# A change to a kernel

A Trainium2 kernel in raw Bass. Each change is traced through the code before it is run; then its result is given, and at the end why.

## The inputs

From the reference program:

~~~python
kernel_name = 'mk_gnn_preln_d4_gnn_r8_39b5a3'
~~~

The reference program's inputs, by name, type and shape:

~~~text
x: float32 [6250, 128]
src: int32 [106250]
dst: int32 [106250]
edge_attr_128: float32 [106250, 128]
edge_attr_128_n2: float32 [106250, 128]
edge_weight: float32 [106250]
L0_gnn_Wl1: float32 [128, 128]
L0_gnn_bl1: float32 [128]
L0_gnn_Wr1: float32 [128, 128]
L0_gnn_br1: float32 [128]
L0_gnn_att1: float32 [8, 16]
L0_gnn_bias1: float32 [128]
L0_gnn_Wl2: float32 [128, 64]
L0_gnn_bl2: float32 [64]
L0_gnn_Wr2: float32 [128, 64]
L0_gnn_br2: float32 [64]
L0_gnn_att2: float32 [1, 64]
L0_gnn_bias2: float32 [64]
L0_gnn_Wlin: float32 [64, 128]
L0_gnn_blin: float32 [128]
L1_gnn_W: float32 [128, 128]
L1_gnn_b: float32 [128]
L1_gnn_ln_gamma: float32 [128]
L1_gnn_ln_beta: float32 [128]
L2_gnn_W1: float32 [128, 128]
L2_gnn_b1: float32 [128]
L2_gnn_W2: float32 [128, 128]
L2_gnn_b2: float32 [128]
L2_gnn_g1: float32 [128]
L2_gnn_be1: float32 [128]
L2_gnn_W3: float32 [128, 128]
L2_gnn_b3: float32 [128]
L2_gnn_g2: float32 [128]
L2_gnn_be2: float32 [128]
L3_gnn_W_init: float32 [128, 128]
L3_gnn_W1: float32 [128, 128]
L3_gnn_b1: float32 [128]
L3_gnn_W2: float32 [128, 128]
L3_gnn_b2: float32 [128]
L3_gnn_W3: float32 [128, 128]
L3_gnn_b3: float32 [128]
~~~

## The kernel

This version passes the check below. Parts that the changes do not touch are left out, as marked.

~~~python
from contextlib import ExitStack
import numpy as np
import concourse.bass as bass
from concourse import mybir
ALU = mybir.AluOpType
ACT = mybir.ActivationFunctionType
F32 = mybir.dt.float32
I32 = mybir.dt.int32
BF16 = mybir.dt.bfloat16
AX_X = mybir.AxisListType.X
DVE = mybir.EngineType.DVE
PE = mybir.EngineType.PE
SP = mybir.EngineType.SP
P = 128
N, D, E = 6250, 128, 106250
NB = -(-N // P)
NPAD = NB * P
LAST = N - (NB - 1) * P
FRONT = P
TAIL = 2 * P
GT = 4
RING = 4
SORT_T = -(-E // P)
TILES = -(-((E + NB * (P - 1)) // P) // (GT * RING)) * GT * RING
GROUPS = TILES // GT
TCOL = -(-TILES // P)
TTAB = TCOL * P
BIG = 1e30
EPS = 1e-5
H1, C1, C2 = 8, 16, 64
SLOPE = 0.2
NCH = 7
WMAX = D + 2 * H1 + 2
EP, EC = 125, E // 125
class Sems:
    SOFT = ("gathered", "windows", "scattered")
    def __init__(self, nc, most=32):
        self.nc, self.names = nc, {}
        self.pool = [nc.alloc_semaphore(f"pool{i}") for i in range(most)]
# ... lines 40 to 42 left out
    def __call__(self, name):
        if name not in self.names:
            soft = name.startswith(self.SOFT)
            self.names[name] = self.nc.alloc_semaphore(f"{name}_{self.nc.next_id()}") if soft else self.free.pop(0)
        return self.names[name]
    def end_stage(self):
        self.nc.all_engine_barrier(sems_to_clear=self.ids)
        self.names, self.free = {}, list(self.pool)
class Chain:
    def __init__(self, sem, base=0, settle=None):
        self.sem, self.n, self.settle = sem, base, settle
    def run(self, eng, ins_of, by=1):
        wait(eng, self.sem, self.n)
        if self.settle:
            self.settle(eng)
        ins_of().then_inc(self.sem, by)
        self.n = self.n + by
def wait(eng, sem, value):
    if not (isinstance(value, int) and value <= 0):
        eng.wait_ge(sem, value)
def pipeline(nc, pieces):
    most = max(late for _, late in pieces)
    first = -(-(most + RING) // RING) * RING
    def step(turn, u):
        for piece, late in pieces:
            slot = (u - late) % RING
            own = turn + (u - late - slot) // RING
            q = own * RING + slot
            if isinstance(q, int) and not 0 <= q < GROUPS:
                continue
            piece(q, slot, own)
    for t in range(first):
        step(t // RING, t % RING)
    with nc.Fori(first // RING, GROUPS // RING) as turn:
        for u in range(RING):
            step(turn, u)
    for t in range(GROUPS, GROUPS + most):
        step(t // RING, t % RING)
def gnn(nc, A, out):
    S = Sems(nc)
    ve, ac, pe, po, sp = nc.vector, nc.scalar, nc.tensor, nc.gpsimd, nc.sync
    with ExitStack() as ctx:
        def sb(name, shape, dt=F32):
            return ctx.enter_context(nc.sbuf_tensor(name, shape, dt))
        def dram(name, shape, dt=F32):
            return nc.dram_tensor(name, shape, dt).ap()
        ident = sb("ident", [P, P])
        iota_row = sb("iota_row", [P, P])
        iota_col = sb("iota_col", [P, 1])
        ones = sb("ones", [P, P])
        real = sb("real", [P, P])
        before = sb("before", [P, P])
        X = sb("X", [P, NB, D])
        BUF = [sb(f"BUF{i}", [P, NB, D]) for i in range(3)]
        ACC = sb("ACC", [P, NB * WMAX])
        LOCAL = sb("LOCAL", [P, TTAB])
        NEWSEG = sb("NEWSEG", [P, TTAB])
        WEIGHT = sb("WEIGHT", [P, TTAB])
        SRC = sb("SRC", [P, TTAB], I32)
        BLOCK = sb("BLOCK", [1, TTAB], I32)
        START = sb("START", [1, TTAB], I32)
        FLAG = sb("FLAG", [1, 4], I32)
        G = sb("G", [P, RING, GT, D + H1])
        IDX = sb("IDX", [P, RING, GT], I32)
        OH = sb("OH", [P, 2, GT, P])
        st = [sb(f"st{i}", [P, NB * H1]) for i in range(5)]
        dinv_guarded = sb("dinv_guarded", [P, NB])
        dinv = sb("dinv", [P, NB])
        bias = sb("bias", [P, D])
        gain = sb("gain", [P, D])
        att = sb("att", [P, D])
        wmat = sb("wmat", [P, D])
# ... lines 115 to 118 left out
        table = dram("table", [NPAD, D])
        table2 = dram("table2", [NPAD, C2])
        open_d = dram("open_pen", [TTAB * P], BF16)
        close_d = dram("close_pen", [TTAB * P], BF16)
# ... lines 123 to 125 left out
        def psum(stack, name, shape):
            named[0] += 1
            return stack.enter_context(nc.psum_tensor(f"{name}_{named[0]}", shape, F32))
        chain = [None]
        def begin():
            chain[0] = Chain(S("chain"))
        def go(eng, f, by=1):
            chain[0].run(eng, f, by=by)
        def load(dst, src):
            go(sp, lambda: sp.dma_start(dst, src), by=16)
        def end():
            sp.wait_ge(chain[0].sem, chain[0].n)
            S.end_stage()
        def spread(row, width):
            return row.rearrange("(a n) -> a n", a=1).broadcast_to([P, width])
        def settle(eng, name):
            eng.sem_inc(S(f"settled_{name}"), 1)
        def wide(a, n=NB):
            return a.unsqueeze(1).broadcast_to([P, n, a.shape[1]])
        def tall(a, width=D):
            return a.unsqueeze(2).broadcast_to([P, a.shape[1], width])
        def constants():
# ... lines 148 to 200 left out
        def counting_sort():
            NA = NB + 1
# ... lines 203 to 222 left out
                def looped(body, steps, start):
                    with nc.Fori(0, SORT_T) as k:
                        c = Chain(lap, k * steps + start, lambda eng: settle(eng, "sync") if eng is sp else None)
                        body(k, c)
                    return start + SORT_T * steps
# ... lines 228 to 230 left out
                def count(k, c):
                    digits(k, c)
                    c.run(pe, lambda: pe.matmul(pa[:, 0:NA], oh_b, oh_a, start=True, stop=True))
                    c.run(ve, lambda: ve.tensor_tensor(where, where, pa[:, 0:NA], ALU.add))
# ... lines 235 to 284 left out
        def tile_tables():
# ... lines 286 to 369 left out
            end()
        def norm(src, dst, eps=EPS):
            mean, var = st[0][:, 0:NB], st[1][:, 0:NB]
            sq = ACC[:, 0:NB * D].rearrange("p (b d) -> p b d", b=NB)
            go(ve, lambda: ve.tensor_reduce(mean, src, AX_X, ALU.add))
            go(ve, lambda: ve.tensor_scalar(mean, mean, 1.0 / D, None, ALU.mult))
            go(ve, lambda: ve.tensor_tensor(dst, src, tall(mean), ALU.subtract))
            go(ve, lambda: ve.tensor_tensor(sq, dst, dst, ALU.mult))
            go(ve, lambda: ve.tensor_reduce(var, sq, AX_X, ALU.add))
            go(ve, lambda: ve.tensor_scalar(var, var, 1.0 / D, eps, ALU.mult, ALU.add))
            inv_sqrt(var, var)
            go(ve, lambda: ve.tensor_tensor(dst, dst, tall(var), ALU.mult))
        def inv_sqrt(dst, src):
            w = src.shape[1]
            y, t = st[4][:, 0:w], st[4][:, w:2 * w]
            go(ve, lambda: ve.reciprocal(y, src))
            go(ac, lambda: ac.activation(y, y, ACT.Sqrt))
            go(ve, lambda: ve.tensor_tensor(t, y, y, ALU.mult))
            go(ve, lambda: ve.tensor_tensor(t, t, src, ALU.mult))
            go(ve, lambda: ve.tensor_scalar(t, t, -0.5, 1.5, ALU.mult, ALU.add))
            go(ve, lambda: ve.tensor_tensor(dst, y, t, ALU.mult))
        def relu(a):
            go(ve, lambda: ve.tensor_scalar(a, a, 0.0, None, ALU.max))
        def elu(a, tmp):
            go(ve, lambda: ve.tensor_scalar(tmp, a, 0.0, None, ALU.min))
            go(ac, lambda: ac.activation(tmp, tmp, ACT.Exp))
            go(ve, lambda: ve.tensor_scalar(a, a, 0.0, -1.0, ALU.max, ALU.add))
            go(ve, lambda: ve.tensor_tensor(a, a, tmp, ALU.add))
        def dense(src, weight, dst, K=D, M=D, bias_of=None):
            load(wmat[0:K, 0:M], weight)
            if bias_of is not None:
                load(bias[:, 0:M], spread(bias_of, M))
            end()
            turned, copied, product, moved = S("turned"), S("copied"), S("product"), S("moved")
            room = G[:, :, :, :].rearrange("p r t d -> p (r t d)")
            tT = room[:, 0:NCH * P]
            chunk = room[:, NCH * P:NCH * (P + K)].rearrange("p (b k) -> p b k", b=NCH)
            staged = S("staged")
            with ExitStack() as ps:
                tp = psum(ps, "tp", [P, 1024])
                yp = psum(ps, "yp", [P, 8, P])
                pe.sem_inc(turned, 1)
                pe.sem_inc(product, 1)
                ve.sem_inc(moved, 1)
                with nc.Fori(0, NB // NCH) as c:
                    po.wait_ge(turned, c + 1)
                    po.tensor_copy(chunk, src[:, bass.ds(c * NCH, NCH), :]).then_inc(staged, 1)
                    pe.wait_ge(staged, c + 1)
                    settle(pe, "tensor")
                    for j in range(NCH):
                        m = pe.transpose(tp[0:K, j * P:(j + 1) * P], chunk[:, j, :], ident[:, :])
                    m.then_inc(turned, 1)
                    ac.wait_ge(turned, c + 2)
                    ac.wait_ge(product, c + 1)
                    ac.activation(tT[0:K, 0:NCH * P], tp[0:K, 0:NCH * P], ACT.Copy).then_inc(copied, 1)
                    pe.wait_ge(copied, c + 1)
                    pe.wait_ge(moved, c + 1)
                    for j in range(NCH):
                        m = pe.matmul(yp[:, j, 0:M], tT[0:K, j * P:(j + 1) * P], wmat[0:K, 0:M],
                                      start=True, stop=True)
                    m.then_inc(product, 1)
                    ve.wait_ge(product, c + 2)
                    to = dst[:, bass.ds(c * NCH, NCH), :]
                    if bias_of is not None:
                        ve.tensor_tensor(to, yp[:, 0:NCH, 0:M], wide(bias[:, 0:M], NCH), ALU.add).then_inc(moved, 1)
                    else:
                        ve.tensor_copy(to, yp[:, 0:NCH, 0:M]).then_inc(moved, 1)
                ve.wait_ge(moved, NB // NCH + 1)
            S.end_stage()
            begin()
        def store_table(tab, src):
            load(tab.rearrange("(b p) d -> p b d", p=P), src)
        def blocks_of(engine, q):
            return nc.values_load_multi_w_load_instructions(
                BLOCK[0:1, bass.ds(q * GT, GT)], engines=(engine,), min_val=0, max_val=NB - 1,
                skip_runtime_bounds_check_because="a tile's block is a count of blocks, less one")[1]
        def ring(W, H):
            whole = G[:, :, :, :].rearrange("p r t d -> p r (t d)")[:, :, 0:GT * (W + H)]
            return whole, whole[:, :, 0:GT * W].rearrange("p r (t w) -> p r t w", t=GT), whole[:, :, GT * W:]
        def gather_pieces(tab, rows, width, read, kept=None):
            def copy_index(q, slot, turn):
                wait(ac, S(f"gathered{slot}"), 16 * GT * turn)
                ac.activation(IDX[:, slot, :], SRC[:, bass.ds(q * GT, GT)], ACT.Copy).then_inc(S("indexed"), 1)
            def gather(q, slot, turn):
                po.wait_ge(S("indexed"), q + 1)
                wait(po, S(read), q - RING + 1)
                if kept:
                    wait(po, S(f"{kept}{slot}"), 16 * turn)
                settle(po, "pool")
                for j in range(GT):
# ... lines 460 to 463 left out
        def gathered(eng, slot, turn):
            eng.wait_ge(S(f"gathered{slot}"), 16 * GT * (turn + 1))
        def one_hot(tile, k, j, weighted=False):
            if weighted:
                return ve.tensor_scalar(tile[:, j, :], iota_row[:, :], LOCAL[:, bass.ds(k + j, 1)],
                                        WEIGHT[:, bass.ds(k + j, 1)], ALU.is_equal, ALU.mult)
            return ve.tensor_scalar(tile[:, j, :], iota_row[:, :], LOCAL[:, bass.ds(k + j, 1)], None, ALU.is_equal)
        class Adder:
            def __init__(self, acc, sums, width, ready):
                self.acc, self.sums, self.width, self.ready = acc, sums, width, ready
            def start(self, q, slot):
                ve.wait_ge(S(self.ready), q + 1)
                self.q, self.from_ = q, self.sums[slot % 2]
                self.blocks = blocks_of(DVE, q)
            def tile(self, j):
                wait(ve, S("added"), self.q * GT + j)
                at = self.acc[:, bass.ds(self.blocks[j], 1), :].rearrange("p a d -> p (a d)")
                ve.tensor_tensor(at, at, self.from_[:, j, 0:self.width], ALU.add).then_inc(S("added"), 1)
        def interleave(*lists):
            for n in range(max(map(len, lists))):
                for calls in lists:
                    if n < len(calls):
                        calls[n]()
        def gcn_pass(acc):
            with ExitStack() as ps:
                sums = [psum(ps, f"sums{i}", [P, GT, P]) for i in range(2)]
                copy_index, gather = gather_pieces(table, G, D, "g_free")
                adder = Adder(acc, sums, D, "g_free")
                def products(q, slot, turn):
                    pe.wait_ge(S("hot"), q + 1)
                    gathered(pe, slot, turn)
                    wait(pe, S("added"), (q - 1) * GT)
                    for j in range(GT):
                        m = pe.matmul(sums[slot % 2][:, j, :], OH[:, slot % 2, j, :], G[:, slot, j, 0:D],
                                      start=True, stop=True)
                    m.then_inc(S("g_free"), 1)
                def hots(q, slot, turn):
                    wait(ve, S("g_free"), q - 1)
                    for j in range(GT):
                        m = one_hot(OH[:, slot % 2], q * GT, j, True)
                    m.then_inc(S("hot"), 1)
                def add(q, slot, turn):
                    adder.start(q, slot)
                    for j in range(GT):
                        adder.tile(j)
                pipeline(nc, [(copy_index, 0), (gather, 0), (hots, 0), (products, 0), (add, 1)])
                ve.wait_ge(S("added"), GROUPS * GT)
            S.end_stage()
        def pair_pass(acc):
            rooms = BUF[2][:, :, :].rearrange("p b d -> p (b d)")
            PAIR = rooms[:, 0:8 * GT * P].rearrange("p (r t d) -> p r t d", r=4, t=GT)
            EAT = rooms[:, 8 * GT * P:10 * GT * P].rearrange("p (r t d) -> p r t d", r=2, t=GT)
            V = rooms[:, 10 * GT * P:12 * GT * P].rearrange("p (r t d) -> p r t d", r=2, t=GT)
            unsorted = nc.values_load(FLAG[0:1, 0:1], engines=(SP,), min_val=0, max_val=1,
                                      skip_runtime_bounds_check_because="it is a minimum with 1")
            with ExitStack() as ps:
# ... lines 520 to 530 left out
                    def rows(pairs):
                        for j in range(GT):
                            sp.dma_start(PAIR[:, slot, j, :], pairs[bass.ds(at[j], P), :]
                                         ).then_inc(S(f"pair{slot}"), 16)
# ... lines 535 to 545 left out
                def copy_attr(q, slot, turn):
                    h = slot % 2
                    ac.wait_ge(S("attr_turned"), q + 1)
                    wait(ac, S("pre_done"), q - 1)
                    ac.activation(EAT[:, h], turned[h][:, :, :], ACT.Copy).then_inc(S("attr_copied"), 1)
# ... lines 551 to 562 left out
                    ve.tensor_tensor(V[:, h], pre[h][:, :, :], G[:, slot, :, 0:D], ALU.add).then_inc(S("summed"), 1)
                def gelu(q, slot, turn):
                    ac.wait_ge(S("summed"), q + 1)
                    ac.activation(V[:, slot % 2], V[:, slot % 2], ACT.Gelu).then_inc(S("gelu"), 1)
                def times_base(q, slot, turn):
                    h = slot % 2
                    ve.wait_ge(S("gelu"), q + 1)
                    ve.wait_ge(S(f"pair{slot}"), 16 * GT * (turn + 1))
                    ve.tensor_tensor(V[:, h], V[:, h], PAIR[:, slot, :, D:2 * D], ALU.mult).then_inc(S("based"), 1)
                def hots(q, slot, turn):
                    wait(ve, S("v_free"), q - 1)
                    for j in range(GT):
                        m = one_hot(OH[:, slot % 2], q * GT, j)
                    m.then_inc(S("hot"), 1)
                def products(q, slot, turn):
                    h = slot % 2
                    pe.wait_ge(S("hot"), q + 1)
                    pe.wait_ge(S("based"), q + 1)
                    wait(pe, S("added"), (q - 1) * GT)
                    for j in range(GT):
                        m = pe.matmul(sums[h][:, j, :], OH[:, h, j, :], V[:, h, j, :], start=True, stop=True)
                    m.then_inc(S("v_free"), 1)
                def add(q, slot, turn):
                    adder.start(q, slot)
                    for j in range(GT):
                        adder.tile(j)
# ... lines 589 to 593 left out
        def gat_logits(tab, XR, H, C):
            W = H * C
            Z = BUF[2][:, 0:2 * GT, 0:W].rearrange("p (r t) d -> p r t d", r=2)
            OHT = BUF[2][:, 2 * GT:4 * GT, :].rearrange("p (r t) d -> p r t d", r=2)
            TH = GT * H
            LROW = BUF[2][0:TH, 4 * GT:4 * GT + 2, :]
# ... lines 600 to 602 left out
            with ExitStack() as ps:
# ... lines 604 to 613 left out
                def copy_hots(q, slot, turn):
                    ac.wait_ge(S("turned"), q + 1)
                    wait(ac, S("picked"), q - 1)
                    ac.activation(OHT[:, slot % 2], turned[slot % 2][:, :, :], ACT.Copy).then_inc(S("oht"), 1)
# ... lines 618 to 634 left out
                    def leaky():
                        ve.wait_ge(S("z"), q + 1)
                        ve.scalar_tensor_tensor(z, z, SLOPE, z, ALU.mult, ALU.max).then_inc(S("leaky"), 1)
                    def weigh():
                        ve.wait_ge(S("leaky"), q + 1)
                        ve.tensor_tensor(z, z, att_g, ALU.mult).then_inc(S("weighed"), 1)
                    def reduce():
                        ve.wait_ge(S("weighed"), q + 1)
                        ve.tensor_reduce(LOGIT[:, slot, :].rearrange("p (t h) -> p t h", h=H), z.rearrange("p t (h c) -> p t h c", h=H), AX_X,
                                         ALU.add).then_inc(S("logit"), 1)
                    return [add, leaky, weigh, reduce]
                waiting = []
                def hots(q, slot, turn):
                    wait(ve, S("turned"), q - 1)
                    def hot(j):
                        m = one_hot(OH[:, slot % 2], q * GT, j)
                        if j == GT - 1:
                            m.then_inc(S("hot"), 1)
                    interleave(waiting.pop() if waiting else [], [lambda j=j: hot(j) for j in range(GT)])
                def logits(q, slot, turn):
                    waiting.append(logit_steps(q, slot, turn))
                    if isinstance(q, int) and q >= GROUPS - 2:
                        interleave(waiting.pop())
                def turn_logits(q, slot, turn):
                    pe.wait_ge(S("logit"), q + 1)
                    wait(pe, S("lcopied"), q - 1)
                    m = pe.matmul(lrow[slot % 2][0:TH, 0:P], LOGIT[:, slot, :], ident[:, :], start=True, stop=True)
                    m.then_inc(S("lrow"), 1)
                def copy_rows(q, slot, turn):
                    ac.wait_ge(S("lrow"), q + 1)
                    wait(ac, S(f"stored{slot % 2}"), 16 * (turn * (RING // 2) + slot // 2))
                    ac.activation(LROW[:, slot % 2, :], lrow[slot % 2][0:TH, 0:P], ACT.Copy).then_inc(S("lcopied"), 1)
                def keep(q, slot, turn):
                    sp.wait_ge(S("logit"), q + 1)
                    settle(sp, "sync")
                    sp.dma_start(kept_d[bass.ds(q, 1), :, 0:GT * (W + H)].rearrange("a p w -> p (a w)"),
                                 whole[:, slot, :]).then_inc(S(f"kept{slot}"), 16)
                def store_rows(q, slot, turn):
                    sp.wait_ge(S("lcopied"), q + 1)
                    settle(sp, "sync")
                    sp.dma_start(by_group[bass.ds(q, 1)].rearrange("g a e -> (g a) e"), LROW[:, slot % 2, :]
                                 ).then_inc(S(f"stored{slot % 2}"), 16)
                pipeline(nc, [(copy_index, 0), (gather, 0), (logits, 2), (hots, 0), (keep, 2), (turn_logits, 2),
                              (turn_hots, 0), (copy_hots, 0), (pick, 0), (copy_rows, 2), (store_rows, 2)])
                for s in range(RING):
                    sp.wait_ge(S(f"kept{s}"), 16 * (GROUPS // RING))
                for s in range(2):
                    sp.wait_ge(S(f"stored{s}"), 16 * (GROUPS // 2))
            S.end_stage()
        def edge_max(H):
            chunks = P // H
            L = TILES * H
            run = ACC[:, 0:L]
            pens = BUF[2][:, :, :].rearrange("p b d -> p (b d)").bitcast(BF16)[:, 0:L]
            ends = st[0]
            row = st[1]
            begin()
            if H == 1:
                in_dram = [head_d[0:P * L].rearrange("(c n) -> c n", c=chunks)]
                on_chip = [run]
            else:
                assert L % P == 0
                rows_of = head_d[0:P * L].rearrange("(c t h e) -> h c t e", c=chunks, h=H, e=P)
                in_dram = [rows_of[h] for h in range(H)]
                on_chip = [run[h * chunks:(h + 1) * chunks].rearrange("p (t e) -> p t e", e=P) for h in range(H)]
            for h in range(H):
                load(on_chip[h], in_dram[h])
            def direction(pen_d, flip):
                for h in range(H):
                    load(pens[h * chunks:(h + 1) * chunks, :], pen_d[0:TILES * P].rearrange("(c n) -> c n", c=chunks))
                data, pen = (run[:, ::-1], pens[:, ::-1]) if flip else (run, pens)
                last = run[:, 0:1] if flip else run[:, L - 1:L]
                go(ve, lambda: ve.tensor_tensor_scan(data, pen, data, -BIG, ALU.add, ALU.max))
                go(ve, lambda: ve.tensor_reduce(ends[:, 1:2], pen, AX_X, ALU.min))
                go(ve, lambda: ve.tensor_copy(ends[:, 0:1], last))
                value, penalty = row[0:1, 0:P], row[0:1, P:2 * P]
                state, carry = row[0:1, 2 * P:3 * P], st[2][0:1, 0:P]
                with ExitStack() as ps:
                    lines = psum(ps, "lines", [P, 3 * P])
                    for n in range(2):
                        go(pe, lambda: pe.matmul(lines[0:1, n * P:(n + 1) * P], ends[:, n:n + 1], ident[:, :],
                                                 start=True, stop=True))
                    go(ve, lambda: ve.tensor_copy(row[0:1, 0:2 * P], lines[0:1, 0:2 * P]))
                    start = chunks - 1 if flip else 0
                    first = [r.rearrange("a (h c) -> a h c", h=H)[:, :, start] for r in (penalty, carry)]
                    go(ve, lambda: ve.memset(first[0], -BIG))
                    turn = (lambda r: r[:, ::-1]) if flip else (lambda r: r)
                    go(ve, lambda: ve.tensor_tensor_scan(turn(state), turn(penalty), turn(value), -BIG,
                                                         ALU.add, ALU.max))
                    if flip:
                        go(ve, lambda: ve.tensor_copy(carry[:, 0:P - 1], state[:, 1:P]))
                    else:
                        go(ve, lambda: ve.tensor_copy(carry[:, 1:P], state[:, 0:P - 1]))
                    go(ve, lambda: ve.memset(first[1], -BIG))
                    go(pe, lambda: pe.matmul(lines[:, 2 * P:2 * P + 1], carry, ones[0:1, 0:1], start=True, stop=True))
                    go(ve, lambda: ve.tensor_copy(ends[:, 2:3], lines[:, 2 * P:2 * P + 1]))
                go(ve, lambda: ve.tensor_tensor_scan(data, pen, data, ends[:, 2:3], ALU.add, ALU.max))
            direction(open_d, False)
            direction(close_d, True)
            for h in range(H):
                load(in_dram[h], on_chip[h])
            end()
        def gat_sums(acc, H, C):
            W = H * C
            WA = W + 2 * H + 2
            RHS = BUF[2][:, :, :].rearrange("p b d -> p (b d)")[:, 0:2 * GT * WA].rearrange(
                "p (r t w) -> p r t w", r=2, t=GT)
            at = -(-2 * GT * WA // P)
            TH = GT * H
            MX = BUF[2][0:TH, at:at + RING, :]
            DIF = BUF[2][:, at + RING:at + RING + 2, 0:TH].rearrange("p r (t h) -> p r t h", h=H)
            by_group = head_d[0:H * TILES * P].rearrange("(g a e) -> g a e", a=TH, e=P)
            whole, R, LOGIT = ring(W, H)
            with ExitStack() as ps:
# ... lines 749 to 751 left out
                def fetch(q, slot, turn):
                    wait(sp, S("rows"), q - RING + 1)
                    settle(sp, "sync")
                    sp.dma_start(whole[:, slot, :], kept_d[bass.ds(q, 1), :, 0:GT * (W + H)]
                                 .rearrange("a p w -> p (a w)")).then_inc(S(f"got{slot}"), 16)
                    wait(sp, S("mcol"), q - RING + 1)
                    settle(sp, "sync")
                    sp.dma_start(MX[:, slot, :], by_group[bass.ds(q, 1)].rearrange("g a e -> (g a) e")).then_inc(S(f"max{slot}"), 16)
                def turn_max(q, slot, turn):
                    pe.wait_ge(S(f"max{slot}"), 16 * (turn + 1))
                    wait(pe, S("mfirst"), q - 1)
                    m = pe.matmul(mcol[slot % 2][:, 0:TH], MX[:, slot, :], ident[0:TH, 0:TH], start=True, stop=True)
                    m.then_inc(S("mcol"), 1)
                def hots(q, slot, turn):
                    wait(ac, S("summed"), q - 1)
                    for j in range(GT):
                        ac.activation(OH[:, slot % 2, j, :], iota_row[:, :], ACT.Abs, scale=-1.0,
                                      bias=LOCAL[:, bass.ds(q * GT + j, 1)]).then_inc(S("gap"), 1)
                    ac.wait_ge(S("gap"), (q + 1) * GT)
                    ac.activation(OH[:, slot % 2], OH[:, slot % 2], ACT.Relu, scale=-1.0, bias=1.0
                                  ).then_inc(S("hot"), 1)
                def less_max(q, slot, turn):
                    h = slot % 2
                    ve.wait_ge(S("mcol"), q + 1)
                    ve.wait_ge(S(f"got{slot}"), 16 * (turn + 1))
                    wait(ve, S("exp"), q - 1)
                    wait(ve, S("summed"), q - 1)
                    ve.tensor_tensor(DIF[:, h], LOGIT[:, slot, :].rearrange("p (t h) -> p t h", h=H), mcol[h][:, 0:TH].rearrange("p (t h) -> p t h", h=H), ALU.subtract
                                     ).then_inc(S("dif"), 1)
                def first_max(q, slot, turn):
                    h = slot % 2
                    ve.tensor_tensor(RHS[:, h, :, W + H:W + 2 * H], mcol[h][:, 0:TH].rearrange("p (t h) -> p t h", h=H),
                                     NEWSEG[:, bass.ds(q * GT, GT)].unsqueeze(2).broadcast_to([P, GT, H]), ALU.mult
                                     ).then_inc(S("mfirst"), 1)
                def exps(q, slot, turn):
                    h = slot % 2
                    ac.wait_ge(S("dif"), q + 1)
                    ac.activation(RHS[:, h, :, W:W + H], DIF[:, h], ACT.Exp).then_inc(S("exp"), 1)
                    ac.activation(RHS[:, h, :, W + 2 * H], NEWSEG[:, bass.ds(q * GT, GT)], ACT.Copy
                                  ).then_inc(S("extra"), 1)
                    ac.activation(RHS[:, h, :, W + 2 * H + 1], WEIGHT[:, bass.ds(q * GT, GT)], ACT.Copy
                                  ).then_inc(S("extra"), 1)
                def rows(q, slot, turn):
                    h = slot % 2
                    ve.wait_ge(S("exp"), q + 1)
                    ve.tensor_tensor(RHS[:, h, :, 0:W].rearrange("p t (h c) -> p t h c", h=H),
                                     R[:, slot, :, 0:W].rearrange("p t (h c) -> p t h c", h=H),
                                     RHS[:, h, :, W:W + H].unsqueeze(3).broadcast_to([P, GT, H, C]), ALU.mult
                                     ).then_inc(S("rows"), 1)
                def products(q, slot, turn):
                    h = slot % 2
                    pe.wait_ge(S("hot"), q + 1)
                    pe.wait_ge(S("rows"), q + 1)
                    pe.wait_ge(S("mfirst"), q + 1)
                    pe.wait_ge(S("extra"), 2 * (q + 1))
                    wait(pe, S("added"), (q - 1) * GT)
                    for j in range(GT):
                        m = pe.matmul(sums[h][:, j, 0:WA], OH[:, h, j, :], RHS[:, h, j, :], start=True, stop=True)
                    m.then_inc(S("summed"), 1)
                order = []
                def ve_step(piece):
                    def keep_for_later(q, slot, turn):
                        order.append((piece, q, slot, turn))
                    return keep_for_later
                def add(q, slot, turn):
                    adder.start(q, slot)
                    work = [lambda f=f, a=a: f(*a) for f, *a in order]
                    order.clear()
                    interleave([lambda j=j: adder.tile(j) for j in range(GT)], work)
                def flush(q, slot, turn):
                    for f, *a in order:
                        f(*a)
                    order.clear()
                pipeline(nc, [(fetch, 0), (turn_max, 1), (ve_step(less_max), 1), (ve_step(first_max), 1),
                              (ve_step(rows), 2), (add, 4), (flush, 0), (exps, 1), (hots, 1), (products, 3)])
                ve.wait_ge(S("added"), GROUPS * GT)
            S.end_stage()
        def gat_layer(src, name, H, C, K, tab, XL, XR, dst):
            W = H * C
            WA = W + 2 * H + 2
            dense(src, A[f"L0_gnn_Wr{name}"], XR, K, W, A[f"L0_gnn_br{name}"])
            dense(src, A[f"L0_gnn_Wl{name}"], XL, K, W, A[f"L0_gnn_bl{name}"])
            store_table(tab, XL)
            load(att[:, 0:W], spread(A[f"L0_gnn_att{name}"].rearrange("h c -> (h c)"), W))
            acc = ACC[:, 0:NB * WA].rearrange("p (b w) -> p b w", b=NB)
            end()
            gat_logits(tab, XR, H, C)
            edge_max(H)
            begin()
            go(ve, lambda: ve.memset(ACC[:, :], 0.0))
            end()
            gat_sums(acc, H, C)
            begin()
            self_l, m_e, m_all, c_e, c_s = (st[i][:, 0:NB * H].rearrange("p (b h) -> p b h", h=H) for i in range(5))
            Zn = BUF[2][:, :, 0:W]
            go(ve, lambda: ve.tensor_tensor(Zn, XL, XR, ALU.add))
            go(ve, lambda: ve.scalar_tensor_tensor(Zn, Zn, SLOPE, Zn, ALU.mult, ALU.max))
            go(ve, lambda: ve.tensor_tensor(Zn, Zn, wide(att[:, 0:W]), ALU.mult))
            go(ve, lambda: ve.tensor_reduce(self_l, Zn.rearrange("p b (h c) -> p b h c", h=H), AX_X, ALU.add))
            has = acc[:, :, W + 2 * H].unsqueeze(2).broadcast_to([P, NB, H])
            go(ve, lambda: ve.tensor_scalar(m_all, has, -1.0, BIG, ALU.add, ALU.mult))
            go(ve, lambda: ve.tensor_tensor(m_e, acc[:, :, W + H:W + 2 * H], m_all, ALU.add))
            go(ve, lambda: ve.tensor_tensor(m_all, m_e, self_l, ALU.max))
            go(ve, lambda: ve.tensor_tensor(c_e, m_e, m_all, ALU.subtract))
            go(ve, lambda: ve.tensor_tensor(c_s, self_l, m_all, ALU.subtract))
            go(ac, lambda: ac.activation(c_e, c_e, ACT.Exp))
            go(ac, lambda: ac.activation(c_s, c_s, ACT.Exp))
            den = m_e
            go(ve, lambda: ve.tensor_tensor(den, acc[:, :, W:W + H], c_e, ALU.mult))
            go(ve, lambda: ve.tensor_tensor(den, den, c_s, ALU.add))
            go(ve, lambda: ve.reciprocal(den, den))
            go(ve, lambda: ve.tensor_tensor(c_e, c_e, den, ALU.mult))
            go(ve, lambda: ve.tensor_tensor(c_s, c_s, den, ALU.mult))
            def heads(a):
                return a.rearrange("p b (h c) -> p b h c", h=H)
            def each(c):
                return c.unsqueeze(3).broadcast_to([P, NB, H, C])
            go(ve, lambda: ve.tensor_tensor(heads(Zn), heads(acc[:, :, 0:W]), each(c_e), ALU.mult))
            go(ve, lambda: ve.tensor_tensor(heads(dst), heads(XL), each(c_s), ALU.mult))
            go(ve, lambda: ve.tensor_tensor(dst, dst, Zn, ALU.add))
            load(bias[:, 0:W], spread(A[f"L0_gnn_bias{name}"], W))
            go(ve, lambda: ve.tensor_tensor(dst, dst, wide(bias[:, 0:W]), ALU.add))
            elu(dst, Zn)
            return acc[:, :, W + 2 * H + 1]
        def batch_norm_gelu(a, tmp, gamma, beta):
            load(gain[:, :], spread(gamma, D))
            load(bias[:, :], spread(beta, D))
            mean = att[:, :]
            def column_means(src):
                with ExitStack() as ps:
                    tot = psum(ps, "tot", [P, P])
                    lap = S("lap")
                    pe.wait_ge(chain[0].sem, chain[0].n)
                    pe.matmul(tot[:, :], ones[:, :], src[:, 0, :], start=True, stop=False)
                    with pe.Fori(1, NB - 1) as b:
                        pe.matmul(tot[:, :], ones[:, :], src[:, b, :], start=False, stop=False)
                    go(pe, lambda: pe.matmul(tot[:, :], real[:, :], src[:, NB - 1, :], start=False, stop=True))
                    go(ve, lambda: ve.tensor_scalar(mean, tot[:, :], 1.0 / N, None, ALU.mult))
            column_means(a)
            go(ve, lambda: ve.tensor_tensor(a, a, wide(mean), ALU.subtract))
            go(ve, lambda: ve.tensor_tensor(tmp, a, a, ALU.mult))
            column_means(tmp)
            go(ve, lambda: ve.tensor_scalar(mean, mean, EPS, None, ALU.add))
            inv_sqrt(mean, mean)
            go(ve, lambda: ve.tensor_tensor(mean, mean, gain[:, :], ALU.mult))
            go(ve, lambda: ve.tensor_tensor(a, a, wide(mean), ALU.mult))
            go(ve, lambda: ve.tensor_tensor(a, a, wide(bias[:, :]), ALU.add))
            go(ac, lambda: ac.activation(a, a, ACT.Gelu))
        def node_view(t):
            return t[:, :, :]
        Xn, B0, B1, B2 = node_view(X), node_view(BUF[0]), node_view(BUF[1]), node_view(BUF[2])
        accn = ACC[:, 0:NB * D].rearrange("p (b d) -> p b d", b=NB)
        def gcn(src, weight, tmp, scale, bias_of):
            dense(src, weight, tmp)
            go(ve, lambda: ve.tensor_tensor(tmp, tmp, tall(scale), ALU.mult))
            store_table(table, tmp)
            go(ve, lambda: ve.tensor_copy(accn, tmp))
            end()
            gcn_pass(accn)
            begin()
            load(bias[:, :], spread(bias_of, D))
            go(ve, lambda: ve.tensor_tensor(accn, accn, tall(scale), ALU.mult))
            go(ve, lambda: ve.tensor_tensor(accn, accn, wide(bias[:, :]), ALU.add))
# ... lines 915 to 923 left out
        WA = D + 2 * H1 + 2
# ... lines 925 to 936 left out
        go(ve, lambda: ve.tensor_tensor(Xn, Xn, B1, ALU.add))
        norm(Xn, B0)
        relu(B0)
        gcn(B0, A["L1_gnn_W"], B1, dinv_guarded[:, :], A["L1_gnn_b"])
        go(ve, lambda: ve.tensor_copy(B0, accn))
        norm(B0, B1)
        load(gain[:, :], spread(A["L1_gnn_ln_gamma"], D))
# ... lines 944 to 961 left out
        relu(B0)
        dense(B0, A["L3_gnn_W_init"], B2)
        for n in "123":
            gcn(B2 if n == "1" else B0, A["L3_gnn_W" + n], B1, dinv[:, :], A["L3_gnn_b" + n])
            go(ve, lambda: ve.tensor_tensor(B0, accn, B2, ALU.add))
            if n != "3":
                relu(B0)
# ... lines 969 to 973 left out
NODES = ["x"]
EDGES = {"src": (0, TAIL, 0), "dst": (FRONT, TAIL, NPAD), "edge_weight": (0, TAIL, 0), "edge_pair": (0, P, 0)}
TURNED = ["L2_gnn_W1", "L2_gnn_W2", "L2_gnn_W3"]
def kernel(**inputs):
# ... lines 978 to 982 left out
    for name, value in inputs.items():
# ... lines 984 to 993 left out
        args[name] = nc.dram_tensor("in_" + name, a.shape, mybir.dt.from_np(a.dtype), kind="ExternalInput").ap()
    out = nc.dram_tensor("out", (N, D), F32, kind="ExternalOutput").ap()
# ... lines 996 to 998 left out
~~~

## The check

Each version is built for the chip and then run in the instruction-level simulator with its race detector on. The run must end, and the outputs must be finite and agree with the reference within bounds. A version can fail by a data race, a semaphore race, a deadlock, NaN or inf, wrong values, a read of memory that it has not written, or a refusal by the build. The simulator fills memory that was never written with NaN and refuses most reads of bytes that still belong to an earlier tile. The race detector takes semaphore waits and drains, with what follows from them, as order. Queue order serves between TensorE's matmuls and transposes, except in the row-tile case below; on another engine it does not order a compute instruction's write after an earlier compute instruction's read, whatever the distance. It also counts as data races, when nothing orders them, two engines on one PSUM bank and 32-partition quadrant, reads included; two matmuls from different row tiles of one tiling mode into one bank and quadrant; and two Pool instructions in which different Q7 cores both read or both write the same 16 partitions, the cores being counted from each operand's start partition. A wait on an engine's compute instruction covers its earlier compute instructions. Most reads of SBUF or PSUM bytes last written under another tensor's name are refused, padding included.

## Change 1, to the kernel above

~~~diff
--- before.py
+++ after.py
@@ -133,6 +133,11 @@
             chain[0].run(eng, f, by=by)
         def load(dst, src):
             go(sp, lambda: sp.dma_start(dst, src), by=16)
+        def load_all(pairs):
+            sp.wait_ge(chain[0].sem, chain[0].n)
+            for dst, src in pairs:
+                sp.dma_start(dst, src).then_inc(chain[0].sem, 16)
+            chain[0].n += 16 * len(pairs)
         def end():
             sp.wait_ge(chain[0].sem, chain[0].n)
             S.end_stage()
@@ -395,25 +400,26 @@
             go(ac, lambda: ac.activation(tmp, tmp, ACT.Exp))
             go(ve, lambda: ve.tensor_scalar(a, a, 0.0, -1.0, ALU.max, ALU.add))
             go(ve, lambda: ve.tensor_tensor(a, a, tmp, ALU.add))
-        def dense(src, weight, dst, K=D, M=D, bias_of=None):
+        def dense(src, weight, dst, K=D, M=D, bias_of=None, scale=None):
             load(wmat[0:K, 0:M], weight)
             if bias_of is not None:
                 load(bias[:, 0:M], spread(bias_of, M))
             end()
-            turned, copied, product, moved = S("turned"), S("copied"), S("product"), S("moved")
+            staged, turned, copied, product, moved = (S(n) for n in ("staged", "turned", "copied", "product", "moved"))
             room = G[:, :, :, :].rearrange("p r t d -> p (r t d)")
             tT = room[:, 0:NCH * P]
             chunk = room[:, NCH * P:NCH * (P + K)].rearrange("p (b k) -> p b k", b=NCH)
-            staged = S("staged")
+            count = NB // NCH
             with ExitStack() as ps:
                 tp = psum(ps, "tp", [P, 1024])
                 yp = psum(ps, "yp", [P, 8, P])
-                pe.sem_inc(turned, 1)
-                pe.sem_inc(product, 1)
+                for sem in (turned, product):
+                    pe.sem_inc(sem, 1)
                 ve.sem_inc(moved, 1)
-                with nc.Fori(0, NB // NCH) as c:
-                    po.wait_ge(turned, c + 1)
-                    po.tensor_copy(chunk, src[:, bass.ds(c * NCH, NCH), :]).then_inc(staged, 1)
+                def stage(c):
+                    ve.wait_ge(turned, c + 1)
+                    ve.tensor_copy(chunk, src[:, bass.ds(c * NCH, NCH), :]).then_inc(staged, 1)
+                def body(c, more):
                     pe.wait_ge(staged, c + 1)
                     settle(pe, "tensor")
                     for j in range(NCH):
@@ -428,13 +434,22 @@
                         m = pe.matmul(yp[:, j, 0:M], tT[0:K, j * P:(j + 1) * P], wmat[0:K, 0:M],
                                       start=True, stop=True)
                     m.then_inc(product, 1)
+                    if more:
+                        stage(c + 1)
                     ve.wait_ge(product, c + 2)
-                    to = dst[:, bass.ds(c * NCH, NCH), :]
+                    to, result = dst[:, bass.ds(c * NCH, NCH), :], yp[:, 0:NCH, 0:M]
                     if bias_of is not None:
-                        ve.tensor_tensor(to, yp[:, 0:NCH, 0:M], wide(bias[:, 0:M], NCH), ALU.add).then_inc(moved, 1)
+                        m = ve.tensor_tensor(to, result, wide(bias[:, 0:M], NCH), ALU.add)
+                    elif scale is not None:
+                        m = ve.tensor_tensor(to, result, tall(scale[:, bass.ds(c * NCH, NCH)], M), ALU.mult)
                     else:
-                        ve.tensor_copy(to, yp[:, 0:NCH, 0:M]).then_inc(moved, 1)
-                ve.wait_ge(moved, NB // NCH + 1)
+                        m = ve.tensor_copy(to, result)
+                    m.then_inc(moved, 1)
+                stage(0)
+                with nc.Fori(0, count - 1) as c:
+                    body(c, True)
+                body(count - 1, False)
+                ve.wait_ge(moved, count + 1)
             S.end_stage()
             begin()
         def store_table(tab, src):
@@ -697,11 +712,10 @@
                 rows_of = head_d[0:P * L].rearrange("(c t h e) -> h c t e", c=chunks, h=H, e=P)
                 in_dram = [rows_of[h] for h in range(H)]
                 on_chip = [run[h * chunks:(h + 1) * chunks].rearrange("p (t e) -> p t e", e=P) for h in range(H)]
-            for h in range(H):
-                load(on_chip[h], in_dram[h])
-            def direction(pen_d, flip):
-                for h in range(H):
-                    load(pens[h * chunks:(h + 1) * chunks, :], pen_d[0:TILES * P].rearrange("(c n) -> c n", c=chunks))
+            def pen_loads(pen_d):
+                return [(pens[h * chunks:(h + 1) * chunks, :], pen_d[0:TILES * P].rearrange("(c n) -> c n", c=chunks))
+                        for h in range(H)]
+            def direction(flip):
                 data, pen = (run[:, ::-1], pens[:, ::-1]) if flip else (run, pens)
                 last = run[:, 0:1] if flip else run[:, L - 1:L]
                 go(ve, lambda: ve.tensor_tensor_scan(data, pen, data, -BIG, ALU.add, ALU.max))
@@ -729,20 +743,23 @@
                     go(pe, lambda: pe.matmul(lines[:, 2 * P:2 * P + 1], carry, ones[0:1, 0:1], start=True, stop=True))
                     go(ve, lambda: ve.tensor_copy(ends[:, 2:3], lines[:, 2 * P:2 * P + 1]))
                 go(ve, lambda: ve.tensor_tensor_scan(data, pen, data, ends[:, 2:3], ALU.add, ALU.max))
-            direction(open_d, False)
-            direction(close_d, True)
-            for h in range(H):
-                load(in_dram[h], on_chip[h])
+            load_all(list(zip(on_chip, in_dram)) + pen_loads(open_d))
+            direction(False)
+            load_all(pen_loads(close_d))
+            direction(True)
+            load_all(list(zip(in_dram, on_chip)))
             end()
         def gat_sums(acc, H, C):
             W = H * C
             WA = W + 2 * H + 2
-            RHS = BUF[2][:, :, :].rearrange("p b d -> p (b d)")[:, 0:2 * GT * WA].rearrange(
-                "p (r t w) -> p r t w", r=2, t=GT)
-            at = -(-2 * GT * WA // P)
             TH = GT * H
+            RHS = BUF[2][:, :, :].rearrange("p b d -> p (b d)")[:, 0:RING * GT * WA].rearrange(
+                "p (r t w) -> p r t w", r=RING, t=GT)
+            at = -(-RING * GT * WA // P)
+            HOT = BUF[2][:, at:at + RING * GT, :].rearrange("p (r t) d -> p r t d", r=RING)
+            at += RING * GT
             MX = BUF[2][0:TH, at:at + RING, :]
-            DIF = BUF[2][:, at + RING:at + RING + 2, 0:TH].rearrange("p r (t h) -> p r t h", h=H)
+            DIF = BUF[2][:, at + RING:at + 2 * RING, 0:TH].rearrange("p r (t h) -> p r t h", h=H)
             by_group = head_d[0:H * TILES * P].rearrange("(g a e) -> g a e", a=TH, e=P)
             whole, R, LOGIT = ring(W, H)
             with ExitStack() as ps:
@@ -762,51 +779,49 @@
                     wait(pe, S("mfirst"), q - 1)
                     m = pe.matmul(mcol[slot % 2][:, 0:TH], MX[:, slot, :], ident[0:TH, 0:TH], start=True, stop=True)
                     m.then_inc(S("mcol"), 1)
+                def by_head(a):
+                    return a.rearrange("p (t h) -> p t h", h=H)
                 def hots(q, slot, turn):
-                    wait(ac, S("summed"), q - 1)
-                    for j in range(GT):
-                        ac.activation(OH[:, slot % 2, j, :], iota_row[:, :], ACT.Abs, scale=-1.0,
+                    wait(ac, S("summed"), q - RING + 1)
+                    for j in range(GT):
+                        ac.activation(HOT[:, slot, j, :], iota_row[:, :], ACT.Abs, scale=-1.0,
                                       bias=LOCAL[:, bass.ds(q * GT + j, 1)]).then_inc(S("gap"), 1)
+                def exps(q, slot, turn):
+                    ac.wait_ge(S("dif"), q + 1)
+                    ac.activation(RHS[:, slot, :, W:W + H], DIF[:, slot], ACT.Exp).then_inc(S("exp"), 1)
+                    ac.activation(RHS[:, slot, :, W + 2 * H], NEWSEG[:, bass.ds(q * GT, GT)], ACT.Copy
+                                  ).then_inc(S("extra"), 1)
+                    ac.activation(RHS[:, slot, :, W + 2 * H + 1], WEIGHT[:, bass.ds(q * GT, GT)], ACT.Copy
+                                  ).then_inc(S("extra"), 1)
                     ac.wait_ge(S("gap"), (q + 1) * GT)
-                    ac.activation(OH[:, slot % 2], OH[:, slot % 2], ACT.Relu, scale=-1.0, bias=1.0
+                    ac.activation(HOT[:, slot], HOT[:, slot], ACT.Relu, scale=-1.0, bias=1.0
                                   ).then_inc(S("hot"), 1)
                 def less_max(q, slot, turn):
-                    h = slot % 2
                     ve.wait_ge(S("mcol"), q + 1)
                     ve.wait_ge(S(f"got{slot}"), 16 * (turn + 1))
-                    wait(ve, S("exp"), q - 1)
-                    wait(ve, S("summed"), q - 1)
-                    ve.tensor_tensor(DIF[:, h], LOGIT[:, slot, :].rearrange("p (t h) -> p t h", h=H), mcol[h][:, 0:TH].rearrange("p (t h) -> p t h", h=H), ALU.subtract
-                                     ).then_inc(S("dif"), 1)
+                    wait(ve, S("exp"), q - RING + 1)
+                    wait(ve, S("summed"), q - RING + 1)
+                    ve.tensor_tensor(DIF[:, slot], by_head(LOGIT[:, slot, :]), by_head(mcol[slot % 2][:, 0:TH]),
+                                     ALU.subtract).then_inc(S("dif"), 1)
                 def first_max(q, slot, turn):
-                    h = slot % 2
-                    ve.tensor_tensor(RHS[:, h, :, W + H:W + 2 * H], mcol[h][:, 0:TH].rearrange("p (t h) -> p t h", h=H),
+                    ve.tensor_tensor(RHS[:, slot, :, W + H:W + 2 * H], by_head(mcol[slot % 2][:, 0:TH]),
                                      NEWSEG[:, bass.ds(q * GT, GT)].unsqueeze(2).broadcast_to([P, GT, H]), ALU.mult
                                      ).then_inc(S("mfirst"), 1)
-                def exps(q, slot, turn):
-                    h = slot % 2
-                    ac.wait_ge(S("dif"), q + 1)
-                    ac.activation(RHS[:, h, :, W:W + H], DIF[:, h], ACT.Exp).then_inc(S("exp"), 1)
-                    ac.activation(RHS[:, h, :, W + 2 * H], NEWSEG[:, bass.ds(q * GT, GT)], ACT.Copy
-                                  ).then_inc(S("extra"), 1)
-                    ac.activation(RHS[:, h, :, W + 2 * H + 1], WEIGHT[:, bass.ds(q * GT, GT)], ACT.Copy
-                                  ).then_inc(S("extra"), 1)
                 def rows(q, slot, turn):
-                    h = slot % 2
                     ve.wait_ge(S("exp"), q + 1)
-                    ve.tensor_tensor(RHS[:, h, :, 0:W].rearrange("p t (h c) -> p t h c", h=H),
+                    ve.tensor_tensor(RHS[:, slot, :, 0:W].rearrange("p t (h c) -> p t h c", h=H),
                                      R[:, slot, :, 0:W].rearrange("p t (h c) -> p t h c", h=H),
-                                     RHS[:, h, :, W:W + H].unsqueeze(3).broadcast_to([P, GT, H, C]), ALU.mult
+                                     RHS[:, slot, :, W:W + H].unsqueeze(3).broadcast_to([P, GT, H, C]), ALU.mult
                                      ).then_inc(S("rows"), 1)
                 def products(q, slot, turn):
-                    h = slot % 2
                     pe.wait_ge(S("hot"), q + 1)
                     pe.wait_ge(S("rows"), q + 1)
                     pe.wait_ge(S("mfirst"), q + 1)
                     pe.wait_ge(S("extra"), 2 * (q + 1))
                     wait(pe, S("added"), (q - 1) * GT)
                     for j in range(GT):
-                        m = pe.matmul(sums[h][:, j, 0:WA], OH[:, h, j, :], RHS[:, h, j, :], start=True, stop=True)
+                        m = pe.matmul(sums[slot % 2][:, j, 0:WA], HOT[:, slot, j, :], RHS[:, slot, j, :],
+                                      start=True, stop=True)
                     m.then_inc(S("summed"), 1)
                 order = []
                 def ve_step(piece):
@@ -823,7 +838,7 @@
                         f(*a)
                     order.clear()
                 pipeline(nc, [(fetch, 0), (turn_max, 1), (ve_step(less_max), 1), (ve_step(first_max), 1),
-                              (ve_step(rows), 2), (add, 4), (flush, 0), (exps, 1), (hots, 1), (products, 3)])
+                              (ve_step(rows), 2), (add, 4), (flush, 0), (hots, 1), (exps, 1), (products, 3)])
                 ve.wait_ge(S("added"), GROUPS * GT)
             S.end_stage()
         def gat_layer(src, name, H, C, K, tab, XL, XR, dst):
@@ -837,9 +852,7 @@
             end()
             gat_logits(tab, XR, H, C)
             edge_max(H)
-            begin()
-            go(ve, lambda: ve.memset(ACC[:, :], 0.0))
-            end()
+            clear(NB * WA)
             gat_sums(acc, H, C)
             begin()
             self_l, m_e, m_all, c_e, c_s = (st[i][:, 0:NB * H].rearrange("p (b h) -> p b h", h=H) for i in range(5))
@@ -873,23 +886,24 @@
             go(ve, lambda: ve.tensor_tensor(dst, dst, wide(bias[:, 0:W]), ALU.add))
             elu(dst, Zn)
             return acc[:, :, W + 2 * H + 1]
+        def clear(width):
+            po.memset(ACC[:, 0:width // 2], 0.0)
+            ve.memset(ACC[:, width // 2:width], 0.0)
+            S.end_stage()
         def batch_norm_gelu(a, tmp, gamma, beta):
             load(gain[:, :], spread(gamma, D))
             load(bias[:, :], spread(beta, D))
-            mean = att[:, :]
+            mean, total = att[:, :], wmat[:, :]
             def column_means(src):
+                go(ve, lambda: ve.tensor_tensor(src[:, NB - 1, :], src[:, NB - 1, :], real[:, :], ALU.mult))
+                go(ve, lambda: ve.tensor_reduce(total, src.rearrange("p b d -> p d b"), AX_X, ALU.add))
                 with ExitStack() as ps:
                     tot = psum(ps, "tot", [P, P])
-                    lap = S("lap")
-                    pe.wait_ge(chain[0].sem, chain[0].n)
-                    pe.matmul(tot[:, :], ones[:, :], src[:, 0, :], start=True, stop=False)
-                    with pe.Fori(1, NB - 1) as b:
-                        pe.matmul(tot[:, :], ones[:, :], src[:, b, :], start=False, stop=False)
-                    go(pe, lambda: pe.matmul(tot[:, :], real[:, :], src[:, NB - 1, :], start=False, stop=True))
+                    go(pe, lambda: pe.matmul(tot[:, :], ones[:, :], total, start=True, stop=True))
                     go(ve, lambda: ve.tensor_scalar(mean, tot[:, :], 1.0 / N, None, ALU.mult))
             column_means(a)
             go(ve, lambda: ve.tensor_tensor(a, a, wide(mean), ALU.subtract))
-            go(ve, lambda: ve.tensor_tensor(tmp, a, a, ALU.mult))
+            go(ac, lambda: ac.activation(tmp, a, ACT.Square))
             column_means(tmp)
             go(ve, lambda: ve.tensor_scalar(mean, mean, EPS, None, ALU.add))
             inv_sqrt(mean, mean)
@@ -897,15 +911,11 @@
             go(ve, lambda: ve.tensor_tensor(a, a, wide(mean), ALU.mult))
             go(ve, lambda: ve.tensor_tensor(a, a, wide(bias[:, :]), ALU.add))
             go(ac, lambda: ac.activation(a, a, ACT.Gelu))
-        def node_view(t):
-            return t[:, :, :]
-        Xn, B0, B1, B2 = node_view(X), node_view(BUF[0]), node_view(BUF[1]), node_view(BUF[2])
+        Xn, B0, B1, B2 = X[:, :, :], BUF[0][:, :, :], BUF[1][:, :, :], BUF[2][:, :, :]
         accn = ACC[:, 0:NB * D].rearrange("p (b d) -> p b d", b=NB)
-        def gcn(src, weight, tmp, scale, bias_of):
-            dense(src, weight, tmp)
-            go(ve, lambda: ve.tensor_tensor(tmp, tmp, tall(scale), ALU.mult))
-            store_table(table, tmp)
-            go(ve, lambda: ve.tensor_copy(accn, tmp))
+        def gcn(src, weight, scale, bias_of):
+            dense(src, weight, accn, scale=scale)
+            store_table(table, accn)
             end()
             gcn_pass(accn)
             begin()
@@ -937,7 +947,7 @@
         go(ve, lambda: ve.tensor_tensor(Xn, Xn, B1, ALU.add))
         norm(Xn, B0)
         relu(B0)
-        gcn(B0, A["L1_gnn_W"], B1, dinv_guarded[:, :], A["L1_gnn_b"])
+        gcn(B0, A["L1_gnn_W"], dinv_guarded[:, :], A["L1_gnn_b"])
         go(ve, lambda: ve.tensor_copy(B0, accn))
         norm(B0, B1)
         load(gain[:, :], spread(A["L1_gnn_ln_gamma"], D))
@@ -962,7 +972,7 @@
         relu(B0)
         dense(B0, A["L3_gnn_W_init"], B2)
         for n in "123":
-            gcn(B2 if n == "1" else B0, A["L3_gnn_W" + n], B1, dinv[:, :], A["L3_gnn_b" + n])
+            gcn(B2 if n == "1" else B0, A["L3_gnn_W" + n], dinv[:, :], A["L3_gnn_b" + n])
             go(ve, lambda: ve.tensor_tensor(B0, accn, B2, ALU.add))
             if n != "3":
                 relu(B0)
~~~

### Trace

1. The hunks, in order.
   - `load_all`: several SP DMAs on one chain semaphore.
   - `dense`: staging of `chunk` moves from Pool to Vector and runs one trip ahead; last trip peeled; a `scale` branch added.
   - `edge_max`: loads and stores of `run` and `pens` are batched.
   - `gat_sums`: RHS, DIF and a new HOT get RING slots in `BUF[2]`; OH is dropped; `hots` now precedes `exps`, and the Relu moves into `exps`.
   - `gat_layer`: `clear` replaces the chained memset of ACC, split over Pool and Vector.
   - `batch_norm_gelu`: a Vector reduce into `wmat` plus one matmul replaces the PE loop; Square moves to ScalarE.
   - `gcn`: `dense` writes `accn` directly; `tmp` goes.

2. `load_all` counts. In `edge_max` with H=8 the chain starts at 0. Fifteen or sixteen DMAs? `zip(on_chip, in_dram)` gives 8 and `pen_loads` gives 8, so n becomes 256. The next `go` waits for 256, the full total, so partial increments cannot meet it. The Trainium skill warns that two in-flight DMAs sharing a semaphore make an intermediate count meaningless; no intermediate count is waited on here. The first `sp.wait_ge(chain[0].sem, 0)` is met at once. Later batches wait for the preceding scan, so the `close_d` load into `pens` follows its last reader.

3. Do the batched DMAs overlap one another? `on_chip[h]` and `pens` use partitions h*16 to h*16+15. TILES: (106250+6223)/128 = 878.7, rounded up to 880; L = 7040 = 55*128. The DRAM side is indexed by h in `(c t h e)`, so each head names its own 128-element runs. Disjoint. `run` is ACC and `pens` is `BUF[2]`. `end()` waits for all the stores.

4. `dense` trips. NB/NCH = 7, so count = 7. `stage(0)`: turned is 1, met; staged becomes 1. Trip c=0: PE transposes, turned 2; ScalarE waits for 2 and product 1, copied 1; PE matmuls after copied 1 and moved 1, product 2. Vector: `stage(1)` waits turned 2, writes `chunk`, staged 2; then waits product 2 and writes dst, moved 2. Trip c=5 stages 6; the peeled c=6 stages nothing, and the final wait is moved 8 = count+1. No cycle: `stage(c+1)` needs only the transposes of c.

5. Can early staging let PE overwrite `tp` while ScalarE reads it? Transposes of c+1 follow, on PE, the wait `pe.wait_ge(copied, c + 1)` for c. ScalarE has finished by then. `chunk` is rewritten only after `turned` reaches c+2, when its readers are done. `tp` and `yp` take 4096 bytes each, two banks each, so Vector reading `yp` beside new transposes meets no shared bank; matmuls into `yp` wait on `moved`.

6. The scale branch. `tall(scale[:, bass.ds(c * NCH, NCH)], M)` is [128,7,128]; `result` is [128,7,128] in PSUM. One PSUM input and one SBUF input is legal on Vector. `dst=accn` is a view of ACC; src is B0 or B2. `store_table` reads it after `S.end_stage()`, which follows the moved wait. Visible users of old B1 afterwards: `norm(B0, B1)` writes B1 first. Nothing printed reads the lost `tmp`.

7. `gat_sums` room. H=8, C=16: WA=146, RING*GT*WA = 2336, so at = 19; HOT rows 19 to 34; MX 35 to 38; DIF 39 to 42. NB is 49, so it fits. H=1, C=64: WA=68, 1088, at = 9, smaller still. Does anything live in those `BUF[2]` rows? `gat_logits` already overwrites rows 8 to 15 at full width, and Zn is rewritten whole later for W=128; a node table in `BUF[2]` would already have been broken there.

8. Slot reuse at q=4, slot 0. `hots` waits summed 1 (products of 0 done), so HOT slot 0 is free. `exps` follows on the same queue and waits dif 5; `less_max` waited exp 1 and summed 1, so DIF slot 0 and RHS slot 0 are free, as they are for `first_max` and `rows` after it on Vector. At q=3, q-RING+1 = 0 and no wait is needed. Relu reads HOT after gap reaches (q+1)*GT, so the Abs writes are complete. Columns: 0:W from `rows`, W:W+H exp, W+H:W+2H `first_max`, the two last from `extra`; no gap of unwritten bytes. `mcol` and `sums` keep two halves with their former waits.

9. Deadlock under the new order? At step u, ScalarE waits summed >= u-4 (products u-5, issued at step u-2), then dif for u-1. Vector at step u starts `add(u-4)`. The Adder's ready name is in left-out lines; products of u-4 are issued at step u-1 and need rows u-4 (step u-2) and hot u-4 (step u-3). `rows(u-2)` needs exp u-2 from step u-1. PE's products u-3 need rows from step u-1 and additions of u-5 from step u-1. All needs point backwards. Adder internals in `gat_sums` are partly left out, but that code is unaltered.

10. `clear`. `po.memset(ACC[:, 0:width // 2]...)` and `ve.memset(ACC[:, width // 2:width]...)` touch disjoint halves: 3577 and 3577 columns for H=8, 1666 each for H=1. ACC beyond 3332 is no longer zeroed, but `acc` is exactly NB*WA wide. Neither memset increments a semaphore; before, SP waited on the chain. Is `nc.all_engine_barrier` enough before `adder.tile` reads the Pool half? Issue alone is not completion. The Trainium skill says a drain waits for the engine to go fully idle, and the all-engine barrier is built of drain plus wait on every engine; the checker takes drains as order. On that basis the Pool write precedes Vector's later read. The barrier's body is not printed, which leaves some doubt. ACC's earlier DMA reads ended at `edge_max`'s `end()`.

11. Column means. Formerly `real` was lhsT on the last block with `ones` elsewhere: out[m,n] sums real[k,m]*src[k,n]. For every m to hold the same mean, real[k,m] depends on k only, so elementwise multiplication zeroes the padding rows. The construction of `real` is left out. `total` = `wmat` [128,128] is written by the reduce over b, then ones.T @ total sums partitions: the same total. The second pass masks `tmp` after Square, so padding holding mean squared is removed. `wmat` is reloaded by each `dense` and `att` by each GAT layer. Each step is on the chain, including the matmul. Square on a [128, 6272] SBUF operand is within ScalarE's limit.

12. Weighing. Slots, counts and masks agree. The riskiest new access is the Adder's read of the Pool-cleared half of ACC, ordered only by `S.end_stage()` in `clear` through `all_engine_barrier`; if that barrier does not drain, a data race would be the first failure. The forecast is a pass.

Verdict before the run: it passes the check (chance of passing: 79 in 100).

### Result

The version passed the check.

## Why change 1 passed

A near version read memory that it had not written, or went out of bounds:

~~~text
RuntimeError: Attempt to read data for sbuf tensor ACC (id: 16) accessed memory that's partially uninitialized
~~~

From that version to this one:

~~~diff
--- before.py
+++ after.py
@@ -888,8 +888,6 @@
             return acc[:, :, W + 2 * H + 1]
         def clear(width):
-            part = -(-width // 3)
-            ve.memset(ACC[:, 0:part], 0.0)
-            po.memset(ACC[:, part:2 * part], 0.0)
-            ac.activation(ACC[:, 2 * part:width], ACC[:, 2 * part:width], ACT.Copy, scale=0.0)
+            po.memset(ACC[:, 0:width // 2], 0.0)
+            ve.memset(ACC[:, width // 2:width], 0.0)
             S.end_stage()
         def batch_norm_gelu(a, tmp, gamma, beta):
~~~

The easiest place to break was `clear(NB * WA)`. For H=8, WA is 146, so the width is 7154, all of ACC. Before it, `edge_max` fills `run = ACC[:, 0:L]` with L = 880 * 8 = 7040, and `norm` and `accn` reach only column 6272. On the printed lines, columns 7040 to 7153 are first written by `clear`.

The near version cleared its last third with `ac.activation(ACC[:, 2 * part:width], ACC[:, 2 * part:width], ACT.Copy, scale=0.0)`. With part = 2385 it read columns 4770 to 7153, of which the last 114 were likely the unwritten ones. This fits "accessed memory that's partially uninitialized" on ACC. Multiplying by zero is still a read; the check fills unwritten memory with NaN and refuses the read.

The passing lines, `po.memset(ACC[:, 0:width // 2], 0.0)` and `ve.memset(ACC[:, width // 2:width], 0.0)`, read nothing and cover 3577 columns each. The Adder, which reads and writes `at`, then finds every byte written. `S.end_stage()` follows them, and the detector reported no race. The deciding rule comes from the check and the message.

On a chip. No chip run of this version is shown, and a pass in the simulator leaves that open.

The trace in hindsight. The forecast was right. Step 10 examined the deciding lines: the two memsets tile exactly NB*WA columns, though the near version's three parts (2385, 2385 and 2384 columns) tile them too. It judged the ordering and the coverage but did not ask which columns had been written earlier, nor that a clear which reads its target would fail on 7040 to 7153; that risk is closed because a memset reads nothing, not by its coverage count. The pass settles, for the simulator, step 10's doubt about the barrier and the Pool half. Step 11 rested on the left-out construction of `real`, step 9 on a partly left-out Adder setup, and step 7 on an inference about what lives in `BUF[2]`; the pass is consistent with all three.

To carry over: when a buffer clear is split over engines, check that each part only writes: an activation with `scale=0.0` on a float32 buffer such as ACC reads its input, so compare its column range with what earlier stages actually wrote.
